# A change to a kernel

A Trainium2 kernel in Tile for eight cores. Each change is traced through the code before it is run; then its result is given, and at the end why.

## The inputs

From the reference program:

~~~python
kernel_name = 'mk_conv_seq_d2_conv_nchw512_r4_6c5825'
~~~

The reference program's inputs, by name, type and shape, before any split over the cores:

~~~text
x: bfloat16 [32, 128, 32, 32]
L0_conv_gn_w: bfloat16 [128]
L0_conv_gn_b: bfloat16 [128]
L0_conv_qkv_w: bfloat16 [384, 128]
L0_conv_qkv_b: bfloat16 [384]
L0_conv_proj_w: bfloat16 [128, 128]
L0_conv_proj_b: bfloat16 [128]
L1_conv_Wq: bfloat16 [16, 128]
L1_conv_bq: bfloat16 [16]
L1_conv_Wk: bfloat16 [16, 128]
L1_conv_bk: bfloat16 [16]
L1_conv_Wv: bfloat16 [128, 128]
L1_conv_bv: bfloat16 [128]
L1_conv_gamma: bfloat16 [1]
~~~

## The kernel

This version passes the check below. Lines that stand in the diff are not repeated here, as marked.

~~~python
from concourse import mybir
import concourse.bass as bass
from concourse.masks import make_identity
from concourse.libnrt import PhysicalAddress
from concourse.replica_groups import get_dma_mask_from_physical, logical_to_physical_core_id
BF = mybir.dt.bfloat16
F32 = mybir.dt.float32
FR = mybir.dt.float32r
ACTF = mybir.ActivationFunctionType
OP = mybir.AluOpType
AX = mybir.AxisListType
NB = 4
N = 1024
# ... lines 14 to 24 stand in the diff
    out = outs[0][:, :, :, :]
    x_in = ins["x"].rearrange("b c h w -> c b (h w)")
    out_all = out.rearrange("b c h w -> c b (h w)")
    out_v = out.rearrange("(r b) c h w -> b c r (h w)", r=8)
    from contextlib import ExitStack
    with ExitStack() as es:
        cst = es.enter_context(tc.sbuf_pool(name="cst", bufs=1))
# ... lines 32 to 40 stand in the diff
            xs.append(t)
        for arm in tc.SwitchCoreId([mybir.EngineType.SP], n=128):
            r0 = arm.logical % 8 * NB
            for b in range(NB):
                nc.sync.dma_start(out=xs[b][:], in_=x_in[:, r0 + b, :])
        w3 = cst.tile([C, 3, C], BF, name="w3")
        nc.scalar.dma_start(out=w3[:], in_=ins["L0_conv_qkv_w"].rearrange("(t p) c -> p t c", p=C))
        pw = cst.tile([C, C], BF, name="pw")
        nc.sync.dma_start(out=pw[:], in_=ins["L0_conv_proj_w"])
        vecs = cst.tile([C, 8], BF, name="vecs")
        nc.scalar.dma_start(out=vecs[:, 0:1], in_=col(ins["L0_conv_gn_w"]))
        nc.scalar.dma_start(out=vecs[:, 1:2], in_=col(ins["L0_conv_gn_b"]))
        nc.scalar.dma_start(out=vecs[:, 2:5], in_=ins["L0_conv_qkv_b"].rearrange("(t p) -> p t", p=C))
        nc.gpsimd.dma_start(out=vecs[:, 5:6], in_=col(ins["L0_conv_proj_b"]))
        nc.gpsimd.dma_start(out=vecs[:, 6:7], in_=col(ins["L1_conv_bv"]))
        nc.gpsimd.dma_start(out=vecs[:, 7:8], in_=ins["L1_conv_gamma"].unsqueeze(1).to_broadcast([C, 1]))
        wqk = cst.tile([16, 2, C], BF, name="wqk")
        nc.sync.dma_start(out=wqk[:, 0, :], in_=ins["L1_conv_Wq"])
        nc.sync.dma_start(out=wqk[:, 1, :], in_=ins["L1_conv_Wk"])
        wv1 = cst.tile([C, C], BF, name="wv1")
        nc.sync.dma_start(out=wv1[:], in_=ins["L1_conv_Wv"])
        bqk = cst.tile([C, 2], BF, name="bqk")
        nc.gpsimd.memset(bqk[:], 0.0)
# ... lines 64 to 116 stand in the diff
        a0 = cst.tile([C, C], BF, name="a0")
        nc.vector.tensor_scalar(a0[:], p0[:, 0:128], SCALE, None, OP.mult)
        u0 = cst.tile([C, 1], F32, name="u0")
        nc.vector.tensor_scalar(u0[:], p0[:, 128:129], SCALE, None, OP.mult)
        pT = sml.tile([C, 512], BF, name="sm")
        nc.tensor.transpose(pT[:, 0:128], pw[:], ident[:])
        nc.tensor.transpose(pT[:, 128:256], wv1[:], ident[:])
        nc.tensor.transpose(pT[:, 256:272], wqk[:, 0, :], ident[0:16, 0:16])
        nc.tensor.transpose(pT[:, 272:288], wqk[:, 1, :], ident[0:16, 0:16])
        pwT = cst.tile([C, C], BF, name="pwT")
        nc.vector.tensor_copy(pwT[:], pT[:, 0:128])
        wv1T = cst.tile([C, C], FR, name="wv1T")
        nc.vector.tensor_scalar(wv1T[:], pT[:, 128:256], vf[:, 7:8], None, OP.mult)
        wq4 = cst.tile([C, 4, 32], FR, name="wq4")
        wk4 = cst.tile([C, 4, 32], FR, name="wk4")
        zer = cst.tile([C, C], F32, name="zer")
        nc.gpsimd.memset(zer[:], 0.0)
        for w4, o in ((wq4, 256), (wk4, 272)):
            nc.vector.tensor_copy(w4[:].rearrange("p a b -> p (a b)"), zer[:])
            nc.vector.tensor_copy(w4[:, :, 1:17], pT[:, o:o + 16].unsqueeze(1).to_broadcast([C, 4, 16]))
        p1 = sml.tile([C, 512], F32, name="sm")
        nc.tensor.matmul(p1[:, 0:128], w3[:, 2, :], pwT[:], start=True, stop=True)
        nc.tensor.matmul(p1[:, 128:129], pwT[:], vecs[:, 4:5], start=True, stop=True)
        w2 = cst.tile([C, C], BF, name="w2")
        nc.vector.tensor_copy(w2[:], p1[:, 0:128])
        pbv = cst.tile([C, 1], F32, name="pbv")
        nc.vector.tensor_add(pbv[:], p1[:, 128:129], vf[:, 5:6])
        gbv = cst.tile([C, 1], F32, name="gbv")
        nc.vector.tensor_mul(gbv[:], vf[:, 6:7], vf[:, 7:8])
# ... lines 146 to 258 stand in the diff
        def send(cc, k):
            for arm in tc.SwitchCoreId([mybir.EngineType.Pool, mybir.EngineType.SP], n=128):
                rank = arm.logical % 8
                chip = arm.logical - rank
                home = logical_to_physical_core_id(chip)
                if rank == 0:
                    if k == 0:
                        cc.wait_entry_barrier(synchronizes=[r[:] for r in recv] + [fl[:]])
                    total = sum(bin(mask_of(logical_to_physical_core_id(chip + r), home)).count("1")
                                for r in range(1, 8))
                    if k == "flags":
                        continue
                    for kk in ([k - 1] if k else []) + ([k, "flags"] if k == 2 * NB - 1 else []):
                        if kk == "flags":
                            cc.wait_inc(cc.sems[2 * NB], total, acquire=[fl[:]])
                            continue
                        b, hh = divmod(kk, 2)
                        sl = slice(hh * HN, (hh + 1) * HN)
                        nc.sync.dma_start(out=out_v[b][:, 0, sl], in_=fins[b][:, sl])
                        cc.wait_inc(cc.sems[kk], total, acquire=[recv[b][:, :, sl]])
                        nc.sync.dma_start(out=out_v[b][:, 1:8, sl], in_=recv[b][:, :, sl])
                else:
                    pa = PhysicalAddress.from_phys(home)
                    kw = dict(pid=pa.pnc, routing_id=pa.rid, dma_engine_mask=mask_of(arm.pa.phys, home))
                    if k == "flags":
                        cc.remote_dma(fl[0:1, rank:rank + 1], okc[0:1, 1:2], remote_sem=cc.sems[2 * NB], **kw)
                        continue
# ... lines 286 to 414 stand in the diff
                    sl = slice(hh * HN, (hh + 1) * HN)
                    nc.tensor.matmul(p[:], w, src[:, sl], start=True, stop=True)
                    nc.scalar.activation(dst[:, sl], p[:], ACTF.Identity, bias=bias)
            def attend(qf, kk, src, w, resid, bias, dst):
                v = sp.tile([C, 8, C], BF, name="sv")
                for m in range(8):
                    p = spm.tile([C, HN], F32, name="spm")
                    nc.tensor.matmul(p[:, 0:C], src[:, m * C:(m + 1) * C], w, start=True, stop=True)
                    nc.vector.tensor_copy(v[:, m, :], p[:, 0:C])
                for j in range(8):
                    s = sps.tile([C, 2, HN], F32, name="ss")
                    for i in range(2):
                        nc.tensor.matmul(s[:, i, :], qf[:, j * C:(j + 1) * C], kk[:, i * HN:(i + 1) * HN],
                                         start=True, stop=True)
                    nm = sp.tile([C, 3], F32, name="snm")
                    nc.vector.tensor_reduce(nm[:, 0:1], s[:], AX.XY, OP.max, negate=True)
                    p = sp.tile([C, 8, C], BF, name="spr")
                    nc.scalar.activation(p[:].rearrange("p a b -> p (a b)"), s[:].rearrange("p a b -> p (a b)"),
                                         ACTF.Exp, bias=nm[:, 0:1])
                    nc.vector.tensor_reduce(nm[:, 1:2], p[:], AX.XY, OP.add)
                    nc.vector.reciprocal(nm[:, 2:3], nm[:, 1:2])
                    pt = spm.tile([C, 8, C], BF, name="spm")
                    for m in range(8):
                        nc.tensor.transpose(pt[:, m, :], p[:, m, :], ident[:])
                    ptt = sp.tile([C, 8, C], BF, name="spt")
                    nc.vector.tensor_copy(ptt[:], pt[:])
                    o = spm.tile([C, HN], F32, name="spm")
                    for m in range(8):
                        nc.tensor.matmul(o[:, 0:C], ptt[:, m, :], v[:, m, :], start=m == 0, stop=m == 7)
                    on = sp.tile([C, C], BF, name="son")
                    nc.vector.tensor_scalar(on[:], o[:, 0:C], nm[:, 2:3], None, OP.mult)
                    tr = spm.tile([C, 8, C], BF, name="spm")
                    nc.tensor.transpose(tr[:, 0, :], on[:], ident[:])
                    sl = slice(j * C, (j + 1) * C)
                    nc.vector.scalar_tensor_tensor(dst[:, sl], resid[:, sl], bias, tr[:, 0, :], OP.add, OP.add)
            t = sp.tile([C, N], BF, name="st")
            project(a0[:], h, t, u0[:])
            x1 = sp.tile([C, N], FR, name="sx1")
            attend(t, h, h, w2[:], x, pbv[:], x1)
            q = sp.tile([C, N], FR, name="sq4")
            k = sp.tile([C, N], FR, name="sk4")
            project(wq4f, x1, q, bqkf[:, 0:1])
            project(wk4f, x1, k, bqkf[:, 1:2])
            y = sp.tile([C, N], BF, name="sy")
            attend(q[0:32, :], k[0:32, :], x1, wv1T[:], x1[:].bitcast(F32), gbv[:], y)
            nc.sync.dma_start(out=out_all[:, bass.ds(ib, 1), :].rearrange("c b n -> c (b n)"), in_=y[:])
        inner.close()
        fs = cst.tile([1, 2], F32, name="fs")
        nc.vector.tensor_add(fl[0:1, 0:1], fl[0:1, 0:1], okc[0:1, 1:2])
        nc.vector.tensor_reduce(fs[:, 0:1], fl[:], AX.X, OP.add)
        fi = cst.tile([1, 1], mybir.dt.int32, name="fi")
        nc.vector.tensor_scalar(fi[:], fs[:, 0:1], float(9 * NB * N), None, OP.not_equal)
        flag = nc.values_load(fi[0:1, 0:1], min_val=0, max_val=1)
        with tc.If(flag != 0):
            with tc.sbuf_pool(name="sp", bufs=1) as sp, tc.psum_pool(name="sps", bufs=2) as sps, \
                    tc.psum_pool(name="spm", bufs=2) as spm:
                with tc.For_i(0, 8 * NB, 1) as ib:
                    safe_batch(ib, sp, sps, spm)
~~~

## The check

Each version is built for the chip and then run in the instruction-level simulator with its race detector on. The run must end, and the outputs must be finite and agree with the reference within bounds. A version can fail by a data race, a semaphore race, a deadlock, NaN or inf, wrong values, a read of memory that it has not written, or a refusal by the build. The simulator fills memory that was never written with NaN and refuses most reads of bytes that still belong to an earlier tile. Tile gives a tile its slot at its first write; tiles of one tag take their slots in the order in which the code first writes them, while other ready work may be reordered; a deadlock over slots is found when the kernel is built.

## Change 1, to the kernel above

~~~diff
--- before.py
+++ after.py
@@ -14,11 +14,97 @@
 C = 128
 HN = 512
 SAFE_LO, SAFE_HI = 1e-30, 1e30
+BANKS = {"ex": 3, "sm": 3}
+PRI = (0, 3, 1, 40, 6, 8)
 SCALE = float(C) ** -0.5
 def input_shard_spec():
     return {}
 def col(ap):
     return ap.unsqueeze(1)
+class Schedule:
+    LAT = 0.2
+    def __init__(self, slots):
+        self.ops = []
+        self.slots = slots
+    def op(self, eng, deps, emit, prio, alloc=None, release=(), lat=None, k32=0):
+        o = dict(eng=eng, deps=[d for d in deps if d is not None], emit=emit, prio=prio, alloc=alloc,
+                 release=list(release), lat=lat, k32=k32, end=None, start=None)
+        self.ops.append(o)
+        return o
+    def run(self):
+        engines = sorted({e for o in self.ops for e in o["eng"]})
+        free = {e: 0.0 for e in engines}
+        queue = {p: [0.0] * k for p, k in self.slots.items()}
+        head = {p: 0 for p in self.slots}
+        waiting = list(self.ops)
+        order = []
+        now = 0.0
+        lanes = 0.0
+        burst = 0
+        was32 = False
+        while waiting:
+            best = None
+            nxt = float("inf")
+            for o in waiting:
+                if any(d["end"] is None for d in o["deps"]):
+                    continue
+                t0 = max([0.0] + [d["end"] + (self.LAT if d["lat"] is None else d["lat"]) for d in o["deps"]])
+                if o["alloc"]:
+                    q = queue[o["alloc"]][head[o["alloc"]] % self.slots[o["alloc"]]]
+                    if q is None:
+                        continue
+                    t0 = max(t0, q)
+                for e in o["eng"]:
+                    t = max(t0, free[e])
+                    if t <= now:
+                        p = o["prio"]
+                        if e == "PE" and was32 and o["k32"] and burst + o["k32"] <= 4:
+                            p -= 1000
+                        if best is None or p < best[0]:
+                            best = (p, o, e)
+                    else:
+                        nxt = min(nxt, t)
+            if best is None:
+                assert nxt < float("inf"), "no work can start"
+                now = nxt
+                continue
+            _, o, e = best
+            dur = o["eng"][e]
+            o["start"] = now
+            end = now + dur
+            if e == "PE":
+                if o["k32"]:
+                    if was32 and burst + o["k32"] <= 4:
+                        burst += o["k32"]
+                        end = max(lanes, now + dur)
+                        free[e] = now + 0.03
+                    else:
+                        begin = max(now + (0 if was32 else 0.1), lanes if was32 else 0)
+                        end = begin + dur
+                        burst = o["k32"]
+                        free[e] = begin + 0.03
+                    lanes = end
+                    was32 = True
+                else:
+                    if was32:
+                        end = max(lanes, now) + 0.1 + dur
+                    was32 = False
+                    free[e] = end
+            else:
+                free[e] = end
+            o["end"] = end
+            if o["alloc"]:
+                p = o["alloc"]
+                o["slot"] = head[p] % self.slots[p]
+                queue[p][o["slot"]] = None
+                head[p] += 1
+            for r in o["release"]:
+                r["left"] = r.get("left", r.get("users", 1)) - 1
+                if r["left"] == 0:
+                    queue[r["alloc"]][r["slot"]] = end + self.LAT
+            waiting.remove(o)
+            order.append((o, e))
+        return order
 def kernel(tc, ins, outs):
     nc = tc.nc
     ins = {k: v[tuple(slice(None) for _ in v.shape)] for k, v in ins.items()}
@@ -32,9 +118,9 @@
         inner = es.enter_context(ExitStack())
         wk = inner.enter_context(tc.sbuf_pool(name="wk", bufs=2))
         pp = inner.enter_context(tc.sbuf_pool(name="pp", bufs=2))
-        big = inner.enter_context(tc.psum_pool(name="big", bufs=3))
+        big = inner.enter_context(tc.psum_pool(name="big", bufs=BANKS["ex"]))
         mxp = inner.enter_context(tc.psum_pool(name="mxp", bufs=1))
-        sml = inner.enter_context(tc.psum_pool(name="sml", bufs=3))
+        sml = inner.enter_context(tc.psum_pool(name="sml", bufs=BANKS["sm"]))
         xs = []
         for b in range(NB):
             t = cst.tile([C, N], BF, name=f"x{b}")
@@ -64,53 +150,62 @@
         for i, nm in enumerate(("L1_conv_bq", "L1_conv_bk")):
             for j in range(4):
                 nc.gpsimd.dma_start(out=bqk[32 * j + 1:32 * j + 17, i:i + 1], in_=col(ins[nm]))
+        identf = cst.tile([C, C], F32, name="identf")
+        make_identity(nc, identf[:])
         ident = cst.tile([C, C], BF, name="ident")
-        make_identity(nc, ident[:])
+        nc.vector.tensor_copy(ident[:], identf[:])
         g4 = cst.tile([C, 32, 4], F32, name="g4")
         nc.gpsimd.memset(g4[:], 0.25)
         nc.gpsimd.affine_select(out=g4[:], in_=g4[:], compare_op=OP.is_ge, fill=0.0, base=0,
                                 pattern=[[-4, 32], [0, 4]], channel_multiplier=1)
         nc.gpsimd.affine_select(out=g4[:], in_=g4[:], compare_op=OP.is_ge, fill=0.0, base=3,
                                 pattern=[[4, 32], [0, 4]], channel_multiplier=-1)
-        sel = cst.tile([C, 4, 32], BF, name="sel")
-        nc.gpsimd.memset(sel[:], 0.0)
-        nc.gpsimd.memset(sel[:, :, 0:1], 1.0)
         vf = cst.tile([C, 8], F32, name="vf")
         nc.vector.tensor_copy(vf[:], vecs[:])
         bqkf = cst.tile([C, 2], F32, name="bqkf")
         nc.vector.tensor_copy(bqkf[:], bqk[:])
         for j in range(4):
             nc.vector.memset(bqkf[32 * j:32 * j + 1, 1:2], 1.0)
-        mhalf = cst.tile([C, 1], F32, name="mhalf")
+        mhalf = cst.tile([C, NB], F32, name="mhalf")
         nc.gpsimd.memset(mhalf[:], -0.5)
-        hs = [None] * NB
-        def affine(x, pool, psum):
-            st = pool.tile([C, 2, 6], F32, name="st")
-            for i in range(2):
-                nc.vector.bn_stats(st[:, i, :], x[:, i * HN:(i + 1) * HN])
-            ms = pool.tile([C, 2], F32, name="ms")
-            nc.vector.bn_aggr(ms[:], st[:])
-            nc.vector.scalar_tensor_tensor(ms[:, 1:2], ms[:, 0:1], ms[:, 0:1], ms[:, 1:2], OP.mult, OP.add)
-            gp = psum.tile([C, 512], F32, name="spm" if psum.name == "spm" else "sm")
-            nc.tensor.matmul(gp[:, 0:2], g4[:].rearrange("p a b -> p (a b)"), ms[:], start=True, stop=True)
-            gm = pool.tile([C, 2], F32, name="gm")
-            nc.vector.tensor_copy(gm[:], gp[:, 0:2])
-            ve = pool.tile([C, 4], F32, name="ve")
-            nc.vector.tensor_mul(ve[:, 0:1], gm[:, 0:1], gm[:, 0:1])
-            nc.vector.scalar_tensor_tensor(ve[:, 1:2], gm[:, 1:2], 1e-5, ve[:, 0:1], OP.add, OP.subtract)
-            nc.gpsimd.tensor_tensor(ve[:, 2:3], ve[:, 1:2], mhalf[:], OP.pow)
-            ab = pool.tile([C, 3], F32, name="ab")
-            nc.vector.tensor_mul(ab[:, 0:1], ve[:, 2:3], vf[:, 0:1])
-            nc.vector.tensor_mul(ab[:, 1:2], gm[:, 0:1], ab[:, 0:1])
-            nc.vector.scalar_tensor_tensor(ab[:, 2:3], ab[:, 1:2], -1.0, vf[:, 1:2], OP.mult, OP.add)
-            return ab[:, 0:1], ab[:, 2:3]
-        def gnorm(lo, hi):
-            for b in range(lo, hi):
-                aa, bb = affine(xs[b], wk, sml)
-                h = cst.tile([C, N], BF, name=f"h{b}")
-                (nc.vector if b == 0 else nc.gpsimd).tensor_scalar(h[:], xs[b][:], aa, bb, OP.mult, OP.add)
-                hs[b] = h
-        gnorm(0, 1)
+        def affine(tiles, pool, psum, pname):
+            k = len(tiles)
+            ms, sq, gm, ve, rs, aa, bb = (pool.tile([C, NB, 2] if n in ("ms", "gm") else [C, NB], F32, name=n, bufs=1)
+                                          for n in ("ms", "sq", "gm", "ve", "rs", "aa", "bb"))
+            gp = []
+            def stats(i):
+                st = pool.tile([C, 2, 6], F32, name="st")
+                for hh in range(2):
+                    nc.vector.bn_stats(st[:, hh, :], tiles[i][:, hh * HN:(hh + 1) * HN])
+                nc.vector.bn_aggr(ms[:, i, :], st[:])
+            def square():
+                nc.vector.tensor_mul(sq[:, :k], ms[:, :k, 0], ms[:, :k, 0])
+                nc.vector.tensor_add(ms[:, :k, 1], ms[:, :k, 1], sq[:, :k])
+            def group():
+                gp.append(psum.tile([C, 512], F32, name=pname))
+                nc.tensor.matmul(gp[0][:, 0:2 * k], g4[:].rearrange("p a b -> p (a b)"),
+                                 ms[:, :k, :].rearrange("p a b -> p (a b)"), start=True, stop=True)
+            def variance():
+                nc.vector.tensor_copy(gm[:, :k, :], gp[0][:, 0:2 * k].rearrange("p (a b) -> p a b", b=2))
+                nc.vector.tensor_mul(sq[:, :k], gm[:, :k, 0], gm[:, :k, 0])
+                nc.vector.scalar_tensor_tensor(ve[:, :k], gm[:, :k, 1], 1e-5, sq[:, :k], OP.add, OP.subtract)
+            def root():
+                nc.gpsimd.tensor_tensor(rs[:, :k], ve[:, :k], mhalf[:, :k], OP.pow)
+            def coefs():
+                nc.vector.tensor_scalar(aa[:, :k], rs[:, :k], vf[:, 0:1], None, OP.mult)
+                nc.vector.tensor_mul(bb[:, :k], gm[:, :k, 0], aa[:, :k])
+                nc.vector.tensor_scalar(bb[:, :k], bb[:, :k], -1.0, vf[:, 1:2], OP.mult, OP.add)
+            return stats, square, group, variance, root, coefs, aa, bb
+        def affine_now(tiles, pool, psum, pname):
+            stats, square, group, variance, root, coefs, aa, bb = affine(tiles, pool, psum, pname)
+            for i in range(len(tiles)):
+                stats(i)
+            for f in (square, group, variance, root, coefs):
+                f()
+            return aa, bb
+        hs = [cst.tile([C, N], BF, name=f"h{b}") for b in range(NB)]
+        aa, bb = affine_now(xs[0:1], wk, sml, "sm")
+        nc.vector.tensor_scalar(hs[0][:], xs[0][:], aa[:, 0:1], bb[:, 0:1], OP.mult, OP.add)
         p0 = sml.tile([C, 512], F32, name="sm")
         nc.tensor.matmul(p0[:, 0:128], w3[:, 0, :], w3[:, 1, :], start=True, stop=True)
         nc.tensor.matmul(p0[:, 128:129], w3[:, 1, :], vecs[:, 2:3], start=True, stop=True)
@@ -146,113 +241,25 @@
         vts = [cst.tile([C, 8, C + 1], BF, name=f"vt{i}") for i in range(8)]
         for t in vts:
             nc.gpsimd.memset(t[:, :, C:C + 1], 1.0)
-        x1s = [None] * NB
+        x1s = [wk.tile([C, N], FR, name="x1", bufs=NB) for b in range(NB)]
         fins = xs
         rls = cst.tile([C, 2, NB, 8], F32, name="rls")
         wq4f = wq4[:].rearrange("p a b -> p (a b)")
         wk4f = wk4[:].rearrange("p a b -> p (a b)")
-        self_ = sel[:].rearrange("p a b -> p (a b)")
-        def values(lhs, rhs, vt, g, eng):
-            pv = sml.tile([C, 4, C], F32, name="sm")
-            for i in range(4):
-                m = g * 4 + i
-                nc.tensor.matmul(pv[:, i, :], lhs[:, m * C:(m + 1) * C], rhs[:], start=True, stop=True)
-            if eng is nc.scalar:
-                nc.scalar.copy(vt[:, g * 4:(g + 1) * 4, 0:C], pv[:])
-            else:
-                eng.tensor_copy(vt[:, g * 4:(g + 1) * 4, 0:C], pv[:])
-        class Attend:
-            def __init__(self, tag, b, lhsf, rhsf, vt, resid, bias, dst, rl):
-                self.tag, self.b, self.lhsf, self.rhsf, self.vt = tag, b, lhsf, rhsf, vt
-                self.resid, self.bias, self.dst, self.rl = resid, bias, dst, rl
-                self.ps = {}
-                self.o = {}
-            def scores(self, k):
-                hh, p = divmod(k, 4)
-                pt = pp.tile([C, 2, HN], BF, name=f"P{self.tag}{p}")
-                sps = []
-                for i in range(2):
-                    m = 2 * p + i
-                    sp = big.tile([C, HN], F32, name="bg")
-                    nc.tensor.matmul(sp[:], self.lhsf(m), self.rhsf(m, hh), start=True, stop=True)
-                    sps.append(sp)
-                for i in range(2):
-                    nc.scalar.activation(pt[:, i, :], sps[i][:], ACTF.Exp)
-                self.ps[hh, p] = pt
-            def av(self, q, part):
-                hh, j2 = divmod(q, 2)
-                if part == 0:
-                    self.avt = sml.tile([C, 2, C + 1], F32, name="sm")
-                j = 2 * j2 + part
-                for m in range(8):
-                    nc.tensor.matmul(self.avt[:, part, :], self.ps[hh, m // 2][:, m % 2, j * C:(j + 1) * C],
-                                     self.vt[:, m, :], start=m == 0, stop=m == 7)
-                if part == 1:
-                    if j2 == 0:
-                        self.o[hh] = wk.tile([C, 4, C], BF, name=f"o{self.tag}")
-                    rl = self.rl[:, 2 * q:2 * q + 2]
-                    nc.vector.reciprocal(rl, self.avt[:, :, C])
-                    nc.vector.tensor_tensor(self.o[hh][:, 2 * j2:2 * j2 + 2, :], self.avt[:, :, 0:C],
-                                            rl.unsqueeze(2).to_broadcast([C, 2, C]), OP.mult)
-            def back(self, hh):
-                tr = sml.tile([C, 4, C], BF, name="sm")
-                for j in range(4):
-                    nc.tensor.transpose(tr[:, j, :], self.o[hh][:, j, :], ident[:])
-                sl = slice(hh * HN, (hh + 1) * HN)
-                nc.vector.scalar_tensor_tensor(self.dst[:, sl], self.resid[:, sl], self.bias[:],
-                                               tr[:].rearrange("p a b -> p (a b)"), OP.add, OP.add)
-        class Max:
-            def __init__(self, b):
-                self.b, self.x1, self.vt = b, x1s[b], vts[4 + b]
-                self.q4 = wk.tile([C, N], FR, name="q4", bufs=2)
-                self.k4 = wk.tile([C, N], FR, name="k4", bufs=3)
-                self.nm = wk.tile([C, 8], F32, name="nm")
-                self.q4b = wk.tile([C, N], FR, name="q4b", bufs=3)
-                self.dg = wk.tile([C, 8, C], BF, name="dg")
-            def qk(self, hh):
-                sl = slice(hh * HN, (hh + 1) * HN)
-                for w4, dst, i in ((wk4f, self.k4, 1), (wq4f, self.q4, 0)):
-                    pq = sml.tile([C, HN], F32, name="sm")
-                    nc.tensor.matmul(pq[:], w4, self.x1[:, sl], start=True, stop=True)
-                    nc.scalar.activation(dst[:, sl], pq[:], ACTF.Identity, bias=bqkf[:, i:i + 1])
-            def smax(self, j):
-                sp = mxp.tile([C, 2, HN], F32, name="mx")
-                for i in range(2):
-                    g = 32 * (2 * (j % 2) + i)
-                    nc.tensor.matmul(sp[:, i, :], self.q4[g:g + 32, j * C:(j + 1) * C],
-                                     self.k4[g:g + 32, i * HN:(i + 1) * HN], start=True, stop=True)
-                nc.vector.tensor_reduce(self.nm[:, j:j + 1], sp[:], AX.XY, OP.max, negate=True)
-                nc.gpsimd.tensor_scalar(self.dg[:, j, :], ident[:], self.nm[:, j:j + 1], None, OP.mult)
-            def sel(self, hh):
-                pr = sml.tile([C, HN], F32, name="sm")
-                nc.tensor.matmul(pr[:], self_, self.dg[:, hh * 4:hh * 4 + 4, :].rearrange("p a b -> p (a b)"),
-                                 start=True, stop=True)
-                sl = slice(hh * HN, (hh + 1) * HN)
-                nc.vector.tensor_tensor(self.q4b[:, sl], self.q4[:, sl].bitcast(F32), pr[:], OP.add)
-            def lf(self, m):
-                g = 32 * (m % 4)
-                return self.k4[g:g + 32, m * C:(m + 1) * C]
-            def rf(self, m, hh):
-                g = 32 * (m % 4)
-                return self.q4b[g:g + 32, hh * HN:(hh + 1) * HN]
-        def make_t(b, hh, t):
-            pt = sml.tile([C, HN], F32, name="sm")
-            nc.tensor.matmul(pt[:], a0[:], hs[b][:, hh * HN:(hh + 1) * HN], start=True, stop=True)
-            nc.scalar.activation(t[:, hh * HN:(hh + 1) * HN], pt[:], ACTF.Identity, bias=u0[:])
         fl = cst.tile([1, 8], F32, name="fl")
         nc.vector.memset(fl[:], float(NB * N))
         okc = cst.tile([C, 2], F32, name="okc")
         ok = cst.tile([C, 2, NB * 8], F32, name="ok")
         onec = cst.tile([C, 1], F32, name="onec")
         nc.vector.memset(onec[:], 1.0)
-        def count_safe():
+        def safe_rows():
             r0 = rls[:, 0, :, :].rearrange("p a b -> p (a b)")
             nc.vector.tensor_scalar(ok[:, 0, :], r0, SAFE_LO, None, OP.is_ge)
             nc.vector.scalar_tensor_tensor(ok[:, 1, :], r0, SAFE_HI, ok[:, 0, :], OP.is_le, OP.mult)
             nc.vector.tensor_reduce(okc[:, 0:1], ok[:, 1, :], AX.X, OP.add)
-            cp = sml.tile([C, 512], F32, name="sm")
-            nc.tensor.matmul(cp[0:1, 0:1], okc[:, 0:1], onec[:], start=True, stop=True)
-            nc.vector.tensor_copy(okc[0:1, 1:2], cp[0:1, 0:1])
+        def count_safe(box):
+            box.append(sml.tile([C, 512], F32, name="sm"))
+            nc.tensor.matmul(box[0][0:1, 0:1], okc[:, 0:1], onec[:], start=True, stop=True)
         recv = [cst.tile([C, 7, N], BF, name=f"recv{b}") for b in range(NB)]
         def mask_of(src, dst):
             return get_dma_mask_from_physical(src, dst)
@@ -286,129 +293,179 @@
                     b, hh = divmod(k, 2)
                     sl = slice(hh * HN, (hh + 1) * HN)
                     cc.remote_dma(recv[b][:, rank - 1, sl], fins[b][:, sl], remote_sem=cc.sems[k], **kw)
-        done = {}
-        step = [0]
-        def ready(u, lag=1):
-            return u in done and done[u] + lag <= step[0]
-        att0, att1, mx = {}, {}, {}
-        def prep(b):
-            t = wk.tile([C, N], BF, name="t")
-            x1s[b] = wk.tile([C, N], FR, name="x1", bufs=4)
-            h = hs[b]
-            att0[b] = Attend("a", b, lambda m: h[:, m * C:(m + 1) * C], lambda m, hh: t[:, hh * HN:(hh + 1) * HN],
-                             vts[b], xs[b], pbv, x1s[b], rls[:, 0, b, :])
-            return t
-        ts = {0: prep(0)}
         cc = inner.enter_context(tc.collective(replica_groups=[list(range(8))],
                                                shared_outs=[r[:] for r in recv] + [fl[:]], sems=2 * NB + 1))
+        sch = Schedule({"ex": BANKS["ex"], "mx": 1, "sm": BANKS["sm"], "Pa": 16, "Pb": 16})
+        engine = {"ACT": nc.scalar, "DVE": nc.vector}
+        lane = [0]
+        def row(k):
+            lane[0] = (lane[0] + 1) % 4
+            return slice(32 * lane[0], 32 * lane[0] + 32)
+        def add(e, dst, src, bias):
+            if e == "ACT":
+                nc.scalar.activation(dst, src, ACTF.Identity, bias=bias)
+            else:
+                nc.vector.tensor_scalar(dst, src, bias, None, OP.add)
+        def copy(e, dst, src):
+            if e == "ACT":
+                nc.scalar.copy(dst, src)
+            else:
+                nc.vector.tensor_copy(dst, src)
+        def half(hh):
+            return slice(hh * HN, (hh + 1) * HN)
+        def through(pname, pe_dur, pe_deps, pe_emit, ev, ev_emit, prio, tile=(HN, F32), ev_deps=(), lat=None):
+            box = []
+            def first(e):
+                shape, dt = tile
+                box.append(sml.tile([C] + (list(shape) if isinstance(shape, tuple) else [shape]), dt, name="sm"))
+                pe_emit(box[0])
+            a = sch.op({"PE": pe_dur}, pe_deps, first, prio, alloc="sm")
+            z = sch.op(ev, [a] + list(ev_deps), lambda e: ev_emit(e, box[0]), prio, release=[a], lat=lat)
+            return z
+        ADD = {"ACT": 0.571, "DVE": 0.663}
+        CPY = {"ACT": 0.478, "DVE": 0.598}
+        def mm_proj(w, src, hh):
+            return lambda ps: nc.tensor.matmul(ps[:], w, src[:, half(hh)], start=True, stop=True)
+        def values(src, w, vt, g, deps, prio):
+            def pe(ps):
+                for i in range(4):
+                    m = g * 4 + i
+                    nc.tensor.matmul(ps[:, i, :], src[:, m * C:(m + 1) * C], w[:], start=True, stop=True)
+            return through("sm", 0.28, deps, pe, CPY, lambda e, ps: copy(e, vt[:, g * 4:g * 4 + 4, 0:C], ps[:]), prio,
+                           tile=((4, C), F32))
+        def attend(tag, b, score, score_deps, k32, vt, vdeps, resid, bias, dst, rl, prio):
+            res, norms = [], []
+            for hh in range(2):
+                pts, exps = {}, []
+                for m in range(8):
+                    box = []
+                    def pe_h(e, m=m, box=box, hh=hh):
+                        box.append(big.tile([C, HN], F32, name="bg"))
+                        score(box[0], m, hh)
+                    def act(e, m=m, box=box, pts=pts):
+                        pts[m] = pp.tile([C, HN], BF, name=f"P{tag}", bufs=16)
+                        nc.scalar.activation(pts[m][:], box[0][:], ACTF.Exp)
+                    a = sch.op({"PE": 0.27}, score_deps(m, hh), pe_h, prio + 10 * hh + m * 0.1, alloc="ex", k32=k32)
+                    x = sch.op({"ACT": 0.478}, [a], act, prio + 10 * hh + m * 0.1, alloc="P" + tag, release=[a])
+                    exps.append(x)
+                ob = []
+                nrm = []
+                for x in exps:
+                    x["users"] = 4
+                for j2 in range(2):
+                    box = []
+                    parts = []
+                    for part in range(2):
+                        def pe(e, part=part, j2=j2, box=box, pts=pts):
+                            if part == 0:
+                                box.append(sml.tile([C, 2, C + 1], F32, name="sm"))
+                            j = 2 * j2 + part
+                            for m in range(8):
+                                nc.tensor.matmul(box[0][:, part, :], pts[m][:, j * C:(j + 1) * C], vt[:, m, :],
+                                                 start=m == 0, stop=m == 7)
+                        parts.append(sch.op({"PE": 0.53}, exps + vdeps + parts, pe, prio + 10 * hh + 5 + j2 * 0.2 - part * 3,
+                                            alloc="sm" if part == 0 else None, release=exps,
+                                            lat=0.0 if part == 0 else None))
+                    def norm(e, j2=j2, box=box, ob=ob, hh=hh):
+                        if j2 == 0:
+                            ob.append(wk.tile([C, 4, C], BF, name=f"o{tag}"))
+                        q = 2 * hh + j2
+                        r = rl[:, 2 * q:2 * q + 2]
+                        nc.vector.reciprocal(r, box[0][:, :, C])
+                        nc.vector.tensor_tensor(ob[0][:, 2 * j2:2 * j2 + 2, :], box[0][:, :, 0:C],
+                                                r.unsqueeze(2).to_broadcast([C, 2, C]), OP.mult)
+                    nrm.append(sch.op({"DVE": 0.53}, [parts[1]], norm, prio + 10 * hh + 5 + j2 * 0.2 - 3,
+                                      release=[parts[0]]))
+                norms += nrm
+                def pe_b(ps, ob=ob):
+                    for j in range(4):
+                        nc.tensor.transpose(ps[:, j, :], ob[0][:, j, :], ident[:])
+                def back(e, ps, hh=hh):
+                    nc.vector.scalar_tensor_tensor(dst[:, half(hh)], resid[:, half(hh)], bias[:],
+                                                   ps[:].rearrange("p a b -> p (a b)"), OP.add, OP.add)
+                res.append(through("sm", 0.28, nrm, pe_b, {"DVE": 0.663}, back, prio + 10 * hh + 2, tile=((4, C), BF)))
+            return res, norms
+        gstats, gsquare, ggroup, gvariance, groot, gcoefs, gaa, gbb = affine(xs[1:], wk, sml, "sm")
+        hdone = [None] * NB
+        gs = [sch.op({"DVE": 1.25}, [], lambda e, i=i: gstats(i), 60) for i in range(NB - 1)]
+        g1 = sch.op({"DVE": 0.35}, gs, lambda e: gsquare(), 60)
+        g2 = sch.op({"PE": 0.1}, [g1], lambda e: ggroup(), 60, alloc="sm")
+        g3 = sch.op({"DVE": 0.5}, [g2], lambda e: gvariance(), 60, release=[g2])
+        g4_ = sch.op({"POOL": 0.4}, [g3], lambda e: groot(), 60)
+        g5 = sch.op({"DVE": 0.5}, [g4_], lambda e: gcoefs(), 60)
+        for b in range(1, NB):
+            hdone[b] = sch.op({"POOL": 1.5}, [g5], lambda e, b=b: nc.gpsimd.tensor_scalar(
+                hs[b][:], xs[b][:], gaa[:, b - 1:b], gbb[:, b - 1:b], OP.mult, OP.add), 60 + b)
+        norm0 = []
+        for b in range(NB):
+            P0 = 100 * b
+            t = wk.tile([C, N], BF, name="t", bufs=NB)
+            ts = [through("sm", 0.27, [hdone[b]], mm_proj(a0[:], hs[b], hh), ADD,
+                          lambda e, ps, hh=hh, t=t: add(e, t[:, half(hh)], ps[:], u0[:]), P0 + PRI[0] + hh * 5) for hh in range(2)]
+            vs = [values(hs[b], w2, vts[b], g, [hdone[b]], P0 + PRI[1] + g) for g in range(2)]
+            def score0(ps, m, hh, b=b, t=t):
+                nc.tensor.matmul(ps[:], hs[b][:, m * C:(m + 1) * C], t[:, half(hh)], start=True, stop=True)
+            x1d, nn = attend("a", b, score0, lambda m, hh, ts=ts: [ts[hh]], 0, vts[b], vs, xs[b], pbv, x1s[b],
+                             rls[:, 0, b, :], P0 + PRI[2])
+            norm0 += nn
+            P1 = P0 + PRI[3]
+            x1 = x1s[b]
+            q4 = [wk.tile([C, HN], FR, name=f"q4{hh}", bufs=NB) for hh in range(2)]
+            k4 = wk.tile([C, N], FR, name="k4", bufs=NB)
+            nm = wk.tile([C, 8], F32, name="nm")
+            qd, kd = [], []
+            for hh in range(2):
+                kd.append(through("sm", 0.27, [x1d[hh]], mm_proj(wk4f, x1, hh), ADD,
+                                  lambda e, ps, hh=hh, k4=k4: add(e, k4[:, half(hh)], ps[:], bqkf[:, 1:2]), P1))
+                qd.append(through("sm", 0.27, [x1d[hh]], mm_proj(wq4f, x1, hh), ADD,
+                                  lambda e, ps, hh=hh, q4=q4: add(e, q4[hh][:], ps[:], bqkf[:, 0:1]), P1 + 1))
+            ws = [values(x1, wv1T, vts[4 + b], g, [x1d[g]], P1 + PRI[4] + g) for g in range(2)]
+            dmas = []
+            for hh in range(2):
+                mxs = []
+                for j in range(4):
+                    box = []
+                    def pe(e, box=box, hh=hh, j=j, q4=q4, k4=k4):
+                        box.append(mxp.tile([C, 2, HN], F32, name="mx"))
+                        for i in range(2):
+                            g = row(0)
+                            nc.tensor.matmul(box[0][:, i, :], q4[hh][g, j * C:(j + 1) * C], k4[g, half(i)],
+                                             start=True, stop=True)
+                    def mx(e, box=box, hh=hh, j=j, nm=nm):
+                        nc.vector.tensor_reduce(nm[:, 4 * hh + j:4 * hh + j + 1], box[0][:], AX.XY, OP.max, negate=True)
+                    a = sch.op({"PE": 0.28}, kd + [qd[hh]], pe, P1 + 2 + 5 * hh + j * 0.1, alloc="mx", k32=2)
+                    mxs.append(sch.op({"DVE": 1.131}, [a], mx, P1 + 2 + 5 * hh + j * 0.1, release=[a]))
+                tm = wk.tile([4, C], FR, name="tm", bufs=4)
+                def pe_t(ps, hh=hh, nm=nm):
+                    nc.tensor.transpose(ps[0:4, :], nm[:, 4 * hh:4 * hh + 4], identf[:])
+                cp = through("sm", 0.12, mxs, pe_t, {"ACT": 0.2, "DVE": 0.2},
+                             lambda e, ps, tm=tm: copy(e, tm[:], ps[0:4, :]), P1 - 20, tile=(C, F32))
+                def spread(e, hh=hh, tm=tm, q4=q4):
+                    for j in range(4):
+                        nc.sync.dma_start(out=q4[hh][32 * j:32 * j + 1, :].rearrange("p (a c) -> (p a) c", a=4), in_=tm[:])
+                dmas.append(sch.op({"SP": 0.3}, [cp], spread, 0, lat=2.3))
+            def score1(ps, m, hh, q4=q4, k4=k4):
+                g = row(0)
+                nc.tensor.matmul(ps[:], k4[g, m * C:(m + 1) * C], q4[hh][g, :], start=True, stop=True)
+            fin, _ = attend("b", b, score1, lambda m, hh, dmas=dmas: [dmas[hh]], 1, vts[4 + b], ws, x1[:].bitcast(F32),
+                            gbv, fins[b], rls[:, 1, b, :], P1 + PRI[5])
+            for hh in range(2):
+                sch.op({"POOL": 0.2}, [fin[hh]], lambda e, k=2 * b + hh: send(cc, k), 0)
+        box = []
+        f1 = sch.op({"DVE": 0.4}, norm0, lambda e: safe_rows(), 300)
+        f2 = sch.op({"PE": 0.1}, [f1], lambda e: count_safe(box), 300, alloc="sm")
+        f3 = sch.op({"DVE": 0.1}, [f2], lambda e: nc.vector.tensor_copy(okc[0:1, 1:2], box[0][0:1, 0:1]), 300, release=[f2])
+        f4 = sch.op({"POOL": 0.2}, [f3], lambda e: send(cc, "flags"), 0)
+        order = sch.run()
         with tc.manual_schedule(engines={mybir.EngineType.PE, mybir.EngineType.Activation, mybir.EngineType.DVE}):
-            for hh in range(2):
-                make_t(0, hh, ts[0])
-                done["T", 0, hh] = -5
-            for g in range(2):
-                values(hs[0], w2, vts[0], g, nc.vector)
-                done["V", 0, g] = -5
-            gn_done = False
-            kl, ke = 0, 0
-            avq, todo = [], []
-            for b in range(NB):
-                if b:
-                    todo += [("T", b, 0), ("T", b, 1), ("V", b, 0), ("V", b, 1)]
-            def can(u):
-                k, b, i = u
-                if k in ("T", "V"):
-                    return kl >= 8 * (b - 1) + 4 and gn_done
-                if k == "B0":
-                    return ready(("A0", b, 2 * i + 1))
-                if k == "B1":
-                    return ready(("A1", b, 2 * i + 1))
-                if k == "QK":
-                    return ready(("B0", b, i))
-                if k == "W":
-                    return ready(("B0", b, i))
-                if k == "SM":
-                    return ready(("QK", b, 1)) and (i == 0 or ("SM", b, i - 1) in done)
-                if k == "FL":
-                    return ready(("A0", NB - 1, 3))
-                if k == "SEL":
-                    return ready(("SM", b, 4 * i + 3))
-            def run(u):
-                k, b, i = u
-                done[u] = step[0]
-                if k == "T":
-                    if i == 0:
-                        ts[b] = prep(b)
-                    make_t(b, i, ts[b])
-                elif k == "V":
-                    values(hs[b], w2, vts[b], i, nc.vector)
-                elif k == "B0":
-                    att0[b].back(i)
-                elif k == "B1":
-                    att1[b].back(i)
-                    send(cc, 2 * b + i)
-                elif k == "QK":
-                    if i == 0:
-                        mx[b] = Max(b)
-                    mx[b].qk(i)
-                elif k == "W":
-                    values(x1s[b], wv1T, vts[4 + b], i, nc.vector)
-                elif k == "SEL":
-                    mx[b].sel(i)
-                elif k == "FL":
-                    count_safe()
-                    send(cc, "flags")
-            todo += [(k, b, i) for b in range(NB) for k in ("B0", "QK", "W", "SEL", "B1") for i in range(2)]
-            todo.append(("FL", 0, 0))
-            sms = [("SM", b, i) for b in range(NB) for i in range(8)]
-            while todo or avq or kl < 8 * NB or ke < 8 * NB:
-                if kl < 8 * NB and ready(("T", kl // 8, 1), 0):
-                    b = kl // 8
-                    att0[b].scores(kl % 8)
-                    kl += 1
-                    if kl % 4 == 0:
-                        hh = (kl // 4 + 1) % 2
-                        avq += [(step[0], "A0", b, 2 * hh), (step[0], "A0", b, 2 * hh + 1)]
-                if not gn_done and kl >= 2:
-                    gnorm(1, NB)
-                    gn_done = True
-                avs = []
-                if avq and avq[0][0] < step[0]:
-                    avs.append(avq.pop(0)[1:])
-                def av(u, part):
-                    (att0 if u[0] == "A0" else att1)[u[1]].av(u[2], part)
-                for u in avs:
-                    av(u, 0)
-                if sms and can(sms[0]):
-                    u = sms.pop(0)
-                    mx[u[1]].smax(u[2])
-                    done[u] = step[0]
-                if ke < 8 * NB and ready(("SEL", ke // 8, (ke % 8) // 4)):
-                    b = ke // 8
-                    if ke % 8 == 0:
-                        att1[b] = Attend("b", b, mx[b].lf, mx[b].rf, vts[4 + b], x1s[b][:].bitcast(F32), gbv,
-                                         fins[b], rls[:, 1, b, :])
-                    att1[b].scores(ke % 8)
-                    ke += 1
-                    if ke % 4 == 0:
-                        hh = (ke // 4 + 1) % 2
-                        avq += [(step[0], "A1", b, 2 * hh), (step[0], "A1", b, 2 * hh + 1)]
-                for u in avs:
-                    av(u, 1)
-                    done[u] = step[0]
-                n = 0
-                for u in list(todo):
-                    if n < 3 and can(u):
-                        run(u)
-                        todo.remove(u)
-                        n += 1
-                step[0] += 1
-                assert step[0] < 1000
+            for o, e in order:
+                o["emit"](e)
         def safe_batch(ib, sp, sps, spm):
             x = sp.tile([C, N], BF, name="sx")
             nc.sync.dma_start(out=x[:], in_=x_in[:, bass.ds(ib, 1), :].rearrange("c b n -> c (b n)"))
-            aa, bb = affine(x, sp, spm)
+            aa, bb = affine_now([x], sp, spm, "spm")
             h = sp.tile([C, N], BF, name="sh")
-            nc.vector.tensor_scalar(h[:], x[:], aa, bb, OP.mult, OP.add)
+            nc.vector.tensor_scalar(h[:], x[:], aa[:, 0:1], bb[:, 0:1], OP.mult, OP.add)
             def project(w, src, dst, bias, eng=nc.scalar):
                 for hh in range(2):
                     p = spm.tile([C, HN], F32, name="spm")
~~~

### Trace

1. The hunks, in order.
   - Constants: `BANKS`, `PRI`, and a host-side `Schedule` class. It touches no chip memory.
   - Pools: `big` and `sml` sizes now come from `BANKS` (3 and 3).
   - Constants in SBUF: new `identf` F32, `ident` copied from it, `sel` removed, `mhalf` widened to `[C, NB]`.
   - `affine` is split into stages over several tiles: `ms, sq, gm, ve, rs, aa, bb` with `bufs=1`; `hs` is preallocated.
   - `x1s` is preallocated. The classes `Attend` and `Max` and `make_t` are removed; `count_safe` is split in two.
   - The step loop is replaced by `sch.op` records: tags `t`, `q40`, `q41`, `k4`, `nm`, `tm`, `Pa`, `Pb`, `oa`, `ob`, `bg`, `mx`, `sm`.
   - The row maxima now travel by a PE transpose, a copy to `tm`, and four DMAs into rows of `q4[hh]`. They formerly went through `dg`, `sel` and `q4b`.
   - `safe_batch` calls `affine_now`.

2. PSUM space. `big` is 3 tiles of 512 fp32, one bank each, so 3 banks. `mxp` has one `[C, 2, 512]` F32 tile, 2 banks. `sml` takes 3. The total is 8 of 8, unchanged. The `[C, 2, C+1]` fp32 tile is 1032 bytes and fits a bank.

3. SBUF growth. Formerly `Pa0..3` and `Pb0..3` used 2 buffers of 2 KiB each, 32 KiB; now `Pa` and `Pb` use 16 buffers of 1 KiB each, also 32 KiB. `q4` plus `q4b` were 8 + 12 KiB and become 2 x 4 x 2 = 16 KiB. `k4` goes from 12 to 16 KiB, `t` from 4 to 8 KiB. `dg` (4 KiB) disappears. `tm` adds 2 KiB and `identf` 0.5 KiB. The net is a few KiB of growth, so no sum is needed.

4. Could `bufs=1` in `affine` deadlock or expose stale bytes? The first call runs `stats(0)`, `square`, and so on with k = 1, and reads only `:1`. Its last readers are the `hs[0]` `tensor_scalar` on `aa` and `bb`. The second `affine(xs[1:])` writes the next `ms` in `gstats(0)`, emitted later on the DVE, after those readers in program order. For k = 3, `gstats(0..2)` fill `ms[:, 0:3, :]` before `gsquare`, because `g1` depends on all of `gs`. `gaa[:, b - 1:b]` for b = 1..3 uses columns 0..2, all written. This closes.

5. Does the schedule order first writes consistently with slots? For `sm`, `alloc="sm"` blocks an op until the modelled slot is free, and `norm` releases the av tile through `parts[0]`. In `through`, `a` allocates and `z` releases. With three slots, an av tile needs its second part, which has no allocation and depends only on `exps`, `vdeps` and the first part, so it can always proceed. For `Pa`, `exps` have `users` 4, one per part over j2 = 0, 1; the fourth releases the slot, and 16 slots cover two halves of 8. `nm` has 2 buffers and is not modelled: the third `nm` is written by batch 2's first reduction, which needs batch 2's `x1d`, at priority above 240. Batch 0's transposes sit at P1 - 20 = 20. This order is very likely kept, though the printed numbers do not prove it.

6. Is the transpose legal? `nc.tensor.transpose(ps[0:4, :], nm[:, 4 * hh:4 * hh + 4], identf[:])` takes an F32 `[128, 4]` input with an F32 identity into an F32 `[4, 128]` PSUM slice. The Trainium skill's PSUM page says transposes write the input dtype uncast, so F32 matches the tile. `mxs` holds all four reductions, so columns 4hh..4hh+3 are written first. The copy into `tm`, declared `[4, C], FR`, is an engine conversion on ACT or DVE, like the existing FR writes of `q4` and `wv1T`.

7. The new transport: `nc.sync.dma_start(out=q4[hh][32 * j:32 * j + 1, :].rearrange("p (a c) -> (p a) c", a=4), in_=tm[:])`. For hh = 0, j = 0 the destination is partition 0, 512 elements viewed as 4 x 128; the source is `tm`'s 4 partitions of 128. For j = 3 it is partition 96. Counts agree: 512 and 512. The row of `q4[hh]` is 512 elements, equal to 4 x 128, so p and a merge into one dim with step 128. That dim does not step a whole row, which is a doubtful form for an SBUF operand.

8. Which dtypes meet in that DMA? `tm` is FR, and `q4` comes from `wk.tile([C, HN], FR, name=f"q4{hh}", bufs=NB)`, also FR. The names are equal, so is it a plain copy? The Trainium skill's page on DMA bandwidth and descriptors states that a float32r source is read as float32, so a float32r destination always casts. It lists a cast during DMA as SWDGE only, meaning issued from GpSimd, and says this split is enforced at build time. The issuing engine here is `nc.sync`, which is HWDGE. No `bitcast(F32)` stands on either side, although the same code uses that form for `x1[:].bitcast(F32)`. The suspicion therefore does not close.

9. Did any other printed DMA already use an FR destination? The `x`, `w3`, `pw`, `vecs`, `wqk` and `wv1` loads fill BF tiles, and the safe path stores the BF tile `sy` to `out`. `recv` and `fins` are BF, and `fl` is F32. Every FR tile was formerly written by ACT or DVE. The `spread` DMA is thus the first with an FR destination. It is emitted for every batch and half, 8 x 4 = 32 times, unconditionally while the kernel is built.

10. Remaining places. `row` yields strips 32, 64, 96, 0 in turn. `pe` writes `box[0][:, 0, :]` and `[:, 1, :]`, two distinct banks from different strips, so row tiles do not share a bank there. Each `score1` tile has its own bank. The reductions read `q4` before `spread` writes row 32j; `dmas` depends on `cp`, and Tile's dependency tracking orders the write after those reads. Row 32j of `q4` holds zero plus bias beforehand, and `k4`'s row 32j holds 1.0, so the added maximum has the right sign (`negate=True`). `send` is queued by `fin[hh]` and waits by tile access. In `safe_batch`, `affine_now([x], ...)` uses k = 1 and `aa[:, 0:1]`, and `spm` remains a valid tag.

11. Weighing. Slots, values and banks trace as consistent, with the unmodelled `nm` slots the one soft spot. The fault met first is the float32r destination of `spread` on the sync queue: by the stated rule it is a cast on a HWDGE engine, met at build, on every schedule. The merged partition dim of step 128 points to the same stage. The forecast is a refusal by the build.

Verdict before the run: the build refuses it (chance of passing: 13 in 100).

### Result

The version was refused by the build.

~~~text
ValueError: only gpsimd can initiate dmas that cast (dtypes that differ, or float32r to float32r), but attempted to cast in_=AP(tensor=Tile(name='tm_782', shape=VecI64([128, 128]), dtype=dt.float32r, base_partition=0, manual_sbuf_range=None, manual_base_name=None, donated_from=None), offset=0, ap=[[128, 4], [1, 128]], const_val=None, runtime_checks=(), dep_tracking_offset=None) to out=AP(tensor=Tile(name='q40_778', shape=VecI64([128, 512]), dtype=dt.float32r, base_partition=0, manual_sbuf_range=None, manual_base_name=None, donated_from=None), offset=0, ap=[[128, 4], [1, 128]], const_val=None, runtime_checks=(), dep_tracking_offset=None)
~~~

## Trying a fix

Step 8 found this: `spread` copies `tm_782` to `q40_778`, both float32r, through `nc.sync.dma_start`, and the message allows such a cast only from gpsimd. Issuing it there keeps the float32r output that the matmul reads. The one printed line covers `q40` and `q41`.

~~~diff
--- before.py
+++ after.py
@@ -443,5 +443,5 @@
                 def spread(e, hh=hh, tm=tm, q4=q4):
                     for j in range(4):
-                        nc.sync.dma_start(out=q4[hh][32 * j:32 * j + 1, :].rearrange("p (a c) -> (p a) c", a=4), in_=tm[:])
+                        nc.gpsimd.dma_start(out=q4[hh][32 * j:32 * j + 1, :].rearrange("p (a c) -> (p a) c", a=4), in_=tm[:])
                 dmas.append(sch.op({"SP": 0.3}, [cp], spread, 0, lat=2.3))
             def score1(ps, m, hh, q4=q4, k4=k4):
~~~

The refusal names the issuing engine, and gpsimd is the one it permits, so this message should vanish. Tile still orders each copy after the reductions and before `score1`. The 32 copies now share the Pool queue with the sends. The destination dim of step 128, the two unmodelled `nm` slots and the new slot order were never reached by the first build and remain the risks. Chance of passing: 62 in 100.

The patched version was refused by the build.

~~~text
ValueError: I-1219: neuron-cc cannot compile the DMA traced at kernel.py:445. Its destination access pattern on q40_778 is [[128, 4], [1, 128]] ([step, count] in elements, after Bass reshaped it to match the other side), starting at element 0. Dim 0 has a step of 128, but dim 0 on SB visits partitions, which are 512 elements apart in this tensor. To stay inside one partition, make that partition dim 0 with a count of 1 and put the steps in later dims, for example tile[p : p + 1, :].rearrange("o (a b) -> o a b", b=...). To visit several partitions, step a multiple of 512 elements, or issue one DMA for each step of dim 0.
~~~

### A second try, on top of the first

The first cause was right and its cast refusal is gone; a second fault that it hid now shows, the doubtful form of step 7. The destination `q4[hh][32 * j:32 * j + 1, :].rearrange("p (a c) -> (p a) c", a=4)` becomes [[128, 4], [1, 128]] on `q40_778`: dim 0 visits partitions, 512 elements apart, yet steps 128. The source `tm[:]` really has four partitions, so its dim 0 must step over them, while the destination must stay in one. A repair has to give each side a legal dim 0. One DMA for each step, from `tm[a:a + 1, :]` to columns `a * C` to `(a + 1) * C`, makes both sides [1, 128]. The same line serves both halves, and no other printed DMA has this form.

~~~diff
--- before.py
+++ after.py
@@ -443,5 +443,6 @@
                 def spread(e, hh=hh, tm=tm, q4=q4):
                     for j in range(4):
-                        nc.gpsimd.dma_start(out=q4[hh][32 * j:32 * j + 1, :].rearrange("p (a c) -> (p a) c", a=4), in_=tm[:])
+                        for a in range(4):
+                            nc.gpsimd.dma_start(out=q4[hh][32 * j:32 * j + 1, a * C:(a + 1) * C], in_=tm[a:a + 1, :])
                 dmas.append(sch.op({"SP": 0.3}, [cp], spread, 0, lat=2.3))
             def score1(ps, m, hh, q4=q4, k4=k4):
~~~

Both sides now have a dim 0 count of 1 and a contiguous run of 128, so neither refusal applies. The pieces write disjoint columns that together fill the 512. The count rises from 32 to 128 DMAs, all on the Pool queue beside the sends. Slot order for `nm` and the other tags, and the sharing of that queue, are still untested; they weigh most. Chance of passing: 66 in 100.

The patched version passed the check.

The run confirms that both refusals are gone and that the outputs agree; the patched version was not run on a chip. The patch cures the faults and keeps the new transport, but gives up the sync queue and needs four times the DMAs. One place is left to mend: `sch.op({"SP": 0.3}, [cp], spread, 0, lat=2.3)` still books the copies on `SP`, although Pool now issues them. No run tested the queue change alone past the second refusal.

## Why change 1 failed

The deciding rule is in the message, and the Trainium skill's page on DMA bandwidth and descriptors gives it too: a float32r destination always casts, whatever the source's name, and a casting DMA belongs to GpSimd. Before the change, ACT and DVE wrote every float32r tile, so no DMA met it.

The second rule concerns the shape. Dim 0 of an on-chip DMA operand visits partitions, so where its count is above 1 it must step whole rows of the tensor. Steps inside one partition belong in a later dim or in separate DMAs. The float32r refusal came first and hid this one.

On a chip. The build refuses this version, so no program exists and nothing reaches a chip.

The trace in hindsight. Two clauses are false, and neither bears on the verdict. Step 11 calls the `nm` slots the one soft spot, but `Schedule` is given only `ex`, `mx`, `sm`, `Pa` and `Pb`, so the reused slots of `tm` (4 buffers for 8 tiles) and of `oa` and `ob` (2 buffers for 8 tiles each) are unmodelled too. Step 10 says that the reductions read `q4`, but they read the PSUM tile `box[0]`; the matmuls before them read `q4`.

Step 8 decided the verdict. Step 9 adds that this is the first DMA into an `FR` tile, with 4 batches x 2 halves x 4 = 32 of them; that recounts correctly.

Step 7's doubt about the merged dim was a second, separate fault: the first result only printed the shape, and the run after the first try refused it. Step 11 was right that it points to the build. Step 5's order of `nm` slots rested on priorities, as it says; the patched version leaves `nm` unmodelled and passed.

To carry over. When a change adds a DMA whose destination is float32r, with no `bitcast(F32)` on it, check the issuing engine: the DMA counts as a cast, even from a float32r source, and only gpsimd may start it. Then check dim 0 of each on-chip side by itself: where its count is above 1 it must step whole partitions, and a first refusal can hide a second.
